# A change to a kernel

A Trainium2 kernel in raw Bass. Each change is traced through the code before it is run; then its result is given, and at the end why.

## The inputs

The reference program's inputs, by name, type and shape:

~~~text
x: float32 [2, 512, 512]
ctx_2048: float32 [2, 1024, 512]
mask_BxS2_bk0: bool [2, 1024]
mask_BxS2_ff1: float32 [2, 1024]
L0_attn_Wq: float32 [512, 512]
L0_attn_Wk: float32 [512, 512]
L0_attn_Wv: float32 [512, 512]
L0_attn_Wo: float32 [512, 512]
L0_ffn_gate_weight: float32 [16, 512]
L0_ffn_e_score_correction_bias: float32 [16]
L0_ffn_gate_proj: float32 [16, 352, 512]
L0_ffn_up_proj: float32 [16, 352, 512]
L0_ffn_down_proj: float32 [16, 512, 352]
L0_ffn_shared_gate_w: float32 [704, 512]
L0_ffn_shared_up_w: float32 [704, 512]
L0_ffn_shared_down_w: float32 [512, 704]
L1_attn_w_in: float32 [3072, 512]
L1_attn_w_out: float32 [512, 2048]
L1_attn_rms_w: float32 [512]
L1_xattn_Wq: float32 [512, 512]
L1_xattn_bq: float32 [512]
L1_xattn_Wk: float32 [512, 512]
L1_xattn_bk: float32 [512]
L1_xattn_Wv: float32 [512, 512]
L1_xattn_bv: float32 [512]
L1_xattn_Wqf: float32 [64, 32]
L1_xattn_Wkf: float32 [64, 32]
L1_xattn_Wo: float32 [512, 512]
L1_xattn_bo: float32 [512]
L1_ffn_w_shared1: float32 [512, 352]
L1_ffn_w_shared2: float32 [352, 512]
L1_ffn_w1: float32 [8, 512, 352]
L1_ffn_w2: float32 [8, 352, 512]
L1_ffn_w_router: float32 [512, 8]
~~~

## The kernel

This version passes the check below. Parts that the changes do not touch are left out, as marked.

~~~python
from contextlib import ExitStack
import concourse.bass as bass
from concourse import mybir
F32 = mybir.dt.float32
F32R = mybir.dt.float32r
BF16 = mybir.dt.bfloat16
U8 = mybir.dt.uint8
ALU = mybir.AluOpType
ACT = mybir.ActivationFunctionType
AX = mybir.AxisListType
P = 128
B, T, D = 2, 512, 512
NTOK = B * T
NT = NTOK // P
TT = T // P
KD = D // P
SC = 1024
CT = SC // P
INNER = 352
ITILES = [(0, 128), (128, 128), (256, 96)]
LN_EPS, RMS_EPS = 1e-5, 1e-6
MASKED = -1e30
SEM_START = 16384
class Mark:
    def __init__(self, sem, value, loop, back=0):
        self.sem, self.value, self.loop, self.back = sem, value, loop, back
class Loop:
    def __init__(self, n, start):
        self.n, self.start, self.per, self.index, self.over = n, start, {}, None, False
class Queue:
    ENGINES = ("pe", "act", "dve", "pool")
    def __init__(self, nc, sems):
        self.nc, self.sems = nc, sems
        self.engines = {"pe": nc.tensor, "act": nc.scalar, "dve": nc.vector, "pool": nc.gpsimd,
                        "sp": nc.sync}
        self.count = {s: 0 for s in sems}
        self.notes = {}
        self.loop_ = None
        self.dry = False
        self.seen = {e: {} for e in self.engines}
        for s in self.ENGINES:
            nc.sync.sem_inc(sems[s], SEM_START)
            self.count[s] = SEM_START
    def note(self, key, *marks):
        self.notes[key] = tuple(marks)
    def at(self, key):
        return self.notes.get(key, ())
    def _value(self, m):
        if m.loop is None:
            return m.value, None
        lp = m.loop
        if lp.over or m.back and lp is not self.loop_:
            return lp.start[m.sem] + (lp.n - 1) * lp.per.get(m.sem, 0) + m.value, None
        return lp.start[m.sem] + m.value - m.back * lp.per.get(m.sem, 0), lp
    def wait(self, eng, *marks):
        if self.dry:
            return
        most = {}
        for m in marks:
            v, lp = self._value(m)
            key = (m.sem, lp)
            most[key] = max(most.get(key, 0), v)
        for (s, lp), v in most.items():
            if self.seen[eng].get((s, lp), -1) >= v:
                continue
            self.seen[eng][(s, lp)] = v
            per = lp.per.get(s, 0) if lp else 0
            assert v > 0, (s, v)
            self.engines[eng].wait_ge(self.sems[s], lp.index * per + v if per else v)
            if per and eng in ("sp", "pool"):
                self.engines[eng].sem_inc(self.sems["passed"], 1)
    def op(self, eng, make, *waits, sem=None, by=1):
        sem = sem or eng
        if not self.dry:
            self.wait(eng, *waits)
            make(self.engines[eng]).then_inc(self.sems[sem], by)
        self.count[sem] += by
        base = self.loop_.start[sem] if self.loop_ else 0
        return Mark(sem, self.count[sem] - base, self.loop_)
    def quiet(self, eng, make, *waits):
        if not self.dry:
            self.wait(eng, *waits)
            make(self.engines[eng])
    def load(self, sem, make, *waits):
        return self.op("sp", make, *waits, sem=sem, by=16)
    def loop(self, n, body):
        lp = Loop(n, dict(self.count))
        before = dict(self.notes)
        self.loop_, self.dry = lp, True
        body(0)
        lp.per = {s: self.count[s] - lp.start[s] for s in self.count}
        ended = self.notes
        self.count = dict(lp.start)
        self.dry = False
        self.notes = dict(before)
        for k, marks in ended.items():
            back = tuple(Mark(m.sem, m.value, lp, 1) for m in marks if m.loop is lp)
            if back:
                self.notes[k] = before.get(k, ()) + back
        with self.nc.Fori(0, n) as i:
            lp.index = i
            body(i)
        assert all(self.count[s] - lp.start[s] == lp.per[s] for s in self.count)
        lp.over, self.loop_ = True, None
        self.count = {s: lp.start[s] + n * lp.per[s] for s in self.count}
        for seen in self.seen.values():
            for s, of in list(seen):
                if of is lp:
                    del seen[(s, of)]
    def fence(self):
        self.wait("sp", *[Mark(s, v, None) for s, v in self.count.items() if v and s != "fence"])
        told = self.op("sp", lambda e: e.nop(), sem="fence")
        for e in self.engines:
            if e != "sp":
                self.wait(e, told)
        self.notes = {}
def program(nc, t):
    ctx = ExitStack()
    with ctx:
        sems = {s: ctx.enter_context(nc.semaphore(f"s_{s}")) for s in
                ("pe", "act", "dve", "pool", "x", "small", "w", "w2", "ctx", "out", "turn0", "turn1", "fence", "passed")}
        q = Queue(nc, sems)
        bank = [ctx.enter_context(nc.psum_tensor(f"bank{i}", [P, 512], F32)) for i in range(8)]
        def sb(name, shape, dt=F32, scope=ctx):
            return scope.enter_context(nc.sbuf_tensor(name, [P] + list(shape), dt))
        X = sb("X", [NT, D])
        YH, YL = sb("YH", [KD, NTOK], F32R), sb("YL", [KD, NTOK], F32R)
# ... lines 128 to 140 left out
        m2 = q.op("pool", lambda e: e.affine_select(
            out=causal[:, :], in_=causal[:, :], compare_op=ALU.is_ge, fill=MASKED, base=0,
            pattern=[[-1, P]], channel_multiplier=1), zero2)
        m3 = q.op("dve", lambda e: e.tensor_copy(identb[:, :], ident[:, :]), m1)
        q.wait("pe", m1, m2, m3)
        attention(k, "a0", t["a0_qkv"], t["a0_wo"], heads=4, qtiles=1, hd=32)
        memory_attention(k, t["ctxT"], t["ctx"], t["mem_mask"])
# ... lines 148 to 154 left out
        end = q.load("out", lambda e: e.dma_start(
            t["out"].rearrange("b (t p) d -> p (b t) d", p=P), X[:, :, :]), *q.at("x"))
        q.wait("sp", end)
        q.fence()
def split(q, eng, hi, lo, src, *waits, scale=None, bias=None):
    hi32 = hi.bitcast(F32)
    if bias is not None:
        m = q.op("act", lambda e: e.activation(hi, src, ACT.Identity, bias=bias), *waits)
        return q.op(eng, lambda e: e.scalar_tensor_tensor(
            out=lo, in0=src, scalar=bias, in1=hi32, op0=ALU.add, op1=ALU.subtract), m)
    if scale is not None:
        m = q.op("act", lambda e: e.activation(hi, src, ACT.Copy, scale=scale), *waits)
        return q.op(eng, lambda e: e.scalar_tensor_tensor(
            out=lo, in0=src, scalar=scale, in1=hi32, op0=ALU.mult, op1=ALU.subtract), m)
    m = q.op("act", lambda e: e.activation(hi, src, ACT.Copy), *waits)
    return q.op(eng, lambda e: e.tensor_tensor(lo, src, hi32, ALU.subtract), m)
def splits(q, eng, parts, *waits, scale=1.0):
    for hi, _, src in parts:
        m = q.op("act", lambda e: e.activation(hi, src, ACT.Copy, scale=scale), *waits)
    for hi, lo, src in parts:
        last = q.op(eng, lambda e: e.scalar_tensor_tensor(
            out=lo, in0=src, scalar=scale, in1=hi.bitcast(F32), op0=ALU.mult, op1=ALU.subtract), m)
    return last
def product(q, out, lhs, rhs, *waits, first=True, last=True, check=True):
    n = len(lhs)
    m = None
    for i, ((lh, ll), (rh, rl)) in enumerate(zip(lhs, rhs)):
        for j, (a, b) in enumerate(((lh, rh), (lh, rl), (ll, rh))):
            make = lambda e: e.matmul(out, a, b, start=first and i == 0 and j == 0,
                                      stop=last and i == n - 1 and j == 2,
                                      skip_group_check=not check)
            if i == n - 1 and j == 2:
                m = q.op("pe", make, *waits)
            else:
                q.quiet("pe", make, *waits)
            waits = ()
    return m
class NormBuffers:
    def __init__(self, k, scope, name, n, y=None, rms=False):
        sb = lambda nm, shape: k["sb"](f"{name}_{nm}", shape, F32, scope)
        self.stats, self.moments, self.var = sb("stats", [n, 6]), sb("moments", [n, 2]), sb("var", [n])
        self.root, self.inv, self.u = sb("root", [n]), sb("inv", [n]), sb("u", [n])
        self.y = [sb(f"y{i}", [D])[:, :] for i in range(min(n, 4))] if y is None else y
        if rms:
            self.w, self.ln, self.shift = sb("w", [KD]), sb("ln", [n]), sb("shift", [n])
def inverse_root(q, f, *waits):
    v, r, u = f.var[:, :], f.inv[:, :], f.u[:, :]
    m = q.op("act", lambda e: e.activation(f.root[:, :], v, ACT.Sqrt), *waits)
    m = q.op("dve", lambda e: e.reciprocal(r, f.root[:, :]), m)
    m = q.op("dve", lambda e: e.tensor_tensor(u, r, r, ALU.mult), m)
    m = q.op("dve", lambda e: e.tensor_tensor(u, u, v, ALU.mult), m)
    m = q.op("dve", lambda e: e.tensor_scalar(u, u, -0.5, 1.5, ALU.mult, ALU.add), m)
    return q.op("dve", lambda e: e.tensor_tensor(r, r, u, ALU.mult), m)
def norm(k, f, n, x, yh, yl, rms=None):
    q, bank, ident = k["q"], k["bank"], k["ident"]
    def stats(of, *waits):
        ms = [q.op("dve", lambda e: e.bn_stats(f.stats[:, i, :], of(i)), *waits) for i in range(n)]
        even, odd = f.stats[:, :, 1:3], f.stats[:, :, 4:6]
        dif, mean, var = f.u[:, :], f.moments[:, :, 0], f.moments[:, :, 1]
        m = q.op("dve", lambda e: e.tensor_tensor(f.moments[:, :, :], even, odd, ALU.add), ms[-1])
        d = q.op("dve", lambda e: e.tensor_tensor(dif, even[:, :, 0], odd[:, :, 0], ALU.subtract))
        v = q.op("dve", lambda e: e.tensor_scalar(var, var, 1.0 / D, None, ALU.mult), m)
        d = q.op("dve", lambda e: e.tensor_tensor(dif, dif, dif, ALU.mult), d)
        q.op("dve", lambda e: e.tensor_scalar(mean, mean, 0.5, None, ALU.mult))
        return q.op("dve", lambda e: e.scalar_tensor_tensor(
            out=var, in0=dif, scalar=0.25, in1=var, op0=ALU.mult, op1=ALU.add), d, v)
# ... lines 221 to 224 left out
    if rms is not None:
# ... lines 226 to 234 left out
        shifted = q.op("dve", lambda e: e.tensor_scalar(f.ln[:, :], f.ln[:, :], 1.0, None, ALU.add), m, neg)
        q.wait("act", got)
        q.wait("dve", got)
    slots = len(f.y)
    ys = []
    def centre(i):
        ys.append(q.op("dve", lambda e: e.tensor_scalar(f.y[i % slots], x(i), f.moments[:, i, 0:1],
                                                        f.inv[:, i:i + 1], ALU.subtract, ALU.mult),
                       m_inv, *q.at(f"ny{i % slots} read")))
# ... lines 244 to 246 left out
    last = None
# ... lines 248 to 275 left out
def attention(k, name, w_qkv, w_out, heads, qtiles, hd, rotary=None, rms=None):
    q, bank, X, YH, YL = k["q"], k["bank"], k["X"], k["YH"], k["YL"]
# ... lines 278 to 283 left out
    raw = sb("raw", [KD, max(cols, 512)])
    WH, WL = sb("WH", [qtiles + 3, KD, P], F32R), sb("WL", [qtiles + 3, KD, P], F32R)
    o_tile = lambda r: qtiles + 2 if r == 0 else r - 1
    QH, QL = sb("QH", [qtiles, NTOK], F32R), sb("QL", [qtiles, NTOK], F32R)
    KH, KL = sb("KH", [heads, NTOK], F32R), sb("KL", [heads, NTOK], F32R)
    VH, VL = sb("VH", [heads, NT, P], F32R), sb("VL", [heads, NT, P], F32R)
    SLOTS = 3
    E = [sb(f"E{i}", [1280]) for i in range(SLOTS)]
    PHL = sb("PHL", [4, 1280], F32R)
    PH, PL = [PHL[:, i, :] for i in range(2)], [PHL[:, 2 + i, :] for i in range(2)]
# ... lines 294 to 307 left out
    ym = q.at("y")
# ... lines 309 to 315 left out
    SR, TR, OB = 4, 3, 7
# ... lines 317 to 320 left out
    def body(j):
# ... lines 322 to 357 left out
        def projected(c, b):
            nonlocal n
            bk, n = n % 8, n + 1
            a = slice(b * T, b * T + T)
            m = product(q, bank[bk][:, :], [w(c, kk) for kk in range(KD)], [y(kk, a) for kk in range(KD)],
                        ready[c], *ym, *q.at(f"bank{bk} read"))
            q.note(f"W{c} read", m)
            return bk, m
        def tile(c):
            for b in range(B):
                bk, m = projected(c, b)
                a = slice(b * T, b * T + T)
                if c < qtiles:
                    done[c, b] = split(q, "dve", QH[:, c, a], QL[:, c, a], bank[bk][:, :], m,
                                       *q.at(f"Q{c} read"), scale=scale)
                else:
                    done[c, b] = splits(q, "dve", [(KH[ps, h, a], KL[ps, h, a], bank[bk][ps, :])
                                                   for h, ps in head_rows], m, *q.at("K read"))
                q.note(f"bank{bk} read", done[c, b])
        def tile_to_rotate(c):
            f = E[slot(c)]
            for b in range(B):
                bk, m = projected(c, b)
                m = q.op("act", lambda e: e.activation(f[:, b * T:b * T + T], bank[bk][:, :], ACT.Copy), m,
                         *q.at(f"E{slot(c)} read"))
                q.note(f"bank{bk} read", m)
            for x in range(4):
                turned[c] = q.load(f"turn{slot(c)}", lambda e: e.dma_start(
                    swapped[slot(c)][32 * x:32 * x + 32, :], f[32 * (x ^ 1):32 * (x ^ 1) + 32, 0:NTOK]),
                    m, *q.at(f"swapped{slot(c)} read"))
        def value_tile():
            for b in range(B):
                bk, m = projected(qtiles + 1, b)
                evac[b] = q.op("act", lambda e: e.activation(E[1][:, b * T:b * T + T], bank[bk][:, :], ACT.Copy),
                               m, *q.at("E1 read"))
                q.note(f"bank{bk} read", evac[b])
# ... lines 394 to 422 left out
        taken, wo = 0, []
        def ring():
            nonlocal taken
            taken += 1
            return (taken - 1) % SR
        o = lambda x, r: x[:, o_tile(r), :, :].rearrange("p k n -> p (k n)")
        def output_weights(r):
            wo.append(split(q, "pool", o(WH, r), o(WL, r), raw[:, r, 0:D], wo_in,
                            *q.at(f"W{o_tile(r)} read")))
            q.note("raw read", *wo)
        def output(g):
            bk = ring()
            a = slice(g * P, g * P + P)
            m = product(q, bank[bk][:, :], [(QH[:, r, a], QL[:, r, a]) for r in range(qtiles)],
                        [(o(WH, r), o(WL, r)) for r in range(qtiles)], *wo,
                        *[OUT[r, g // TT] for r in range(qtiles)], *q.at(f"bank{bk} read"))
            add = q.op("dve", lambda e: e.tensor_tensor(X[:, g, :], bank[bk][:, :], X[:, g, :],
                                                        ALU.add), m, *q.at("x"))
            q.note(f"bank{bk} read", add)
            return m, add
        def scores(n):
            b, r, h = jobs[n]
            for ci, chunk in enumerate(chunks):
                bk = sbank[n, ci] = ring()
                for i, off in chunk:
# ... lines 448 to 450 left out
                    product(q, bank[bk][:, off:off + w_], [(QH[:, r, qs], QL[:, r, qs])],
                            [(KH[:, h, ks], KL[:, h, ks])], done[r, b], done[qtiles, b],
                            *q.at(f"bank{bk} read"), last=False)
                    S[n, ci] = q.op("pe", lambda e: e.matmul(
                        bank[bk][:, off + i * P:off + w_], identb[:, :], causal[:, :],
# ... lines 456 to 471 left out
        def normalise(n):
            sl = (n + 1) % SLOTS
            m = q.op("dve", lambda e: e.reciprocal(inv[:, sl, :], total[:, sl, :]), *EX[n],
                     *NRM.get((n - SLOTS, 3), ()), *q.at(f"inv{sl} read"))
            for i in range(TT):
                a = slice(e_at[i], e_at[i] + P * (i + 1))
                NRM[n, i] = (q.op("pool", lambda e: e.tensor_scalar(
                    E[sl][:, a], E[sl][:, a], inv[:, sl, i:i + 1], 0.0, ALU.mult, ALU.add), m),)
            q.note(f"inv{sl} read", *NRM[n, 3])
        def transposes(n):
            sl = (n + 1) % SLOTS
            for ci, chunk in enumerate(tchunks):
# ... lines 484 to 492 left out
                a = slice(at, at + size)
                TP[n, ci] = split(q, "dve", PH[n % 2][:, a], PL[n % 2][:, a], bank[bk][:, 0:size],
                                  m, *q.at(f"P{n % 2} read"))
                q.note(f"bank{bk} read", TP[n, ci])
            q.note(f"E{sl} read", m)
        def values(n):
            b, r, h = jobs[n]
            for ci, chunk in enumerate(tchunks):
                for sblk, _ in chunk:
# ... lines 502 to 504 left out
                    m = product(q, bank[OB][:, sblk * P:T], [v], [(PH[n % 2][:, a], PL[n % 2][:, a])],
                                TP[n, ci], done["v", b], *(q.at("bank7 read") if h == 0 else ()),
                                first=h == 0 and sblk == 0, last=h == heads - 1 and ci == 2)
            q.note(f"P{n % 2} read", m)
            if h == heads - 1:
                a = slice(b * T, b * T + T)
                OUT[r, b] = split(q, "dve", QH[:, r, a], QL[:, r, a], bank[OB][:, :], m)
                q.note("bank7 read", OUT[r, b])
        J = len(jobs)
# ... lines 514 to 541 left out
def memory_attention(k, ctxT, ctx_rows, mask):
    q, bank, X, YH, YL = k["q"], k["bank"], k["X"], k["YH"], k["YL"]
# ... lines 544 to 549 left out
    CH, CL = sb("CH", [KD, SC], F32R), sb("CL", [KD, SC], F32R)
    RH, RL = sb("RH", [CT, D], F32R), sb("RL", [CT, D], F32R)
# ... lines 552 to 554 left out
    E = [sb(f"E{i}", [SC]) for i in range(2)]
    PH, PL = [sb(f"PH{i}", [SC], F32R) for i in range(2)], [sb(f"PL{i}", [SC], F32R) for i in range(2)]
    top, total = sb("top", [NT, 2]), sb("total", [NT, 2])
    nb, inv = sb("nb", [NT]), sb("inv", [NT])
    m_in = [q.load("small", lambda e: e.dma_start(
        ma[:, b, :], mask[b].rearrange("(a n) -> a n", a=1).broadcast_to([P, SC]))) for b in range(B)][-1]
    z = q.op("pool", lambda e: e.memset(ones[:, :], 0.0))
    z = q.op("pool", lambda e: e.memset(ones[0:1, :], 1.0), z)
    mm, vm, cm, rm = {}, {}, {}, {}
    def load_context(b):
        cl = [q.load(sem, lambda e: e.dma_start(craw[:, a, :], ctxT[b, :, a, :]), *q.at("craw read"))
              for sem, a in (("ctx", slice(0, 2)), ("w", slice(2, 4)))]
        rl = q.load("w2", lambda e: e.dma_start(rraw[:, :, :], ctx_rows[b]), *q.at("rraw read"))
        return cl, rl
    def masks(b):
        m = q.op("pool", lambda e: e.tensor_copy(mf[:, :], ma[:, b, :]), m_in, *q.at("mf read"))
        mm[b] = q.op("pool", lambda e: e.tensor_scalar(mb[:, b, :], mf[:, :], -MASKED, MASKED, ALU.mult,
                                                       ALU.add), m)
        return m
    def valid_(b, m):
        vm[b] = q.op("dve", lambda e: e.tensor_reduce(valid[:, b:b + 1], mf[:, :], AX.X, ALU.max), m)
        q.note("mf read", vm[b])
    def split_context(b, cl, engines):
        ms = []
        for kk in range(KD):
            ms.append(split(q, engines[kk], CH[:, kk, :], CL[:, kk, :], craw[:, kk, :], cl[kk // 2],
                            *q.at("C read")))
        q.note("craw read", *ms)
        cm[b] = ms
    def split_rows(b, rl):
        ms = [split(q, ("pool", "dve")[c % 2], RH[:, c, :], RL[:, c, :], rraw[:, c, :], rl, *q.at("R read"))
              for c in range(CT)]
        q.note("rraw read", *ms[-2:])
        rm[b] = ms[-2:]
    cl, rl = load_context(0)
    kept = masks(0)
    f = NormBuffers(k, s, "m_n", NT)
    split_context(0, cl, ["pool"] * KD)
    norm(k, f, NT, lambda i: X[:, i, :], YH, YL)
    ym = q.at("y")
    valid_(0, kept)
    EX, TP, IM = {}, {}, {}
    def scores(i):
        b = i // TT
        for h in range(2):
            bk = (2 * i + h) % 4
            a = slice(h * 512, h * 512 + 512)
            ts = slice(i * P, i * P + P)
            product(q, bank[bk][:, :], [(YH[:, kk, ts], YL[:, kk, ts]) for kk in range(KD)],
                    [(CH[:, kk, a], CL[:, kk, a]) for kk in range(KD)], *cm[b], *ym,
                    *q.at(f"bank{bk} read"), last=False)
            sm = q.op("pe", lambda e: e.matmul(bank[bk][:, :], ones[:, :], mb[:, b, a], start=False,
                                               stop=True), mm[b], z)
# ... lines 608 to 621 left out
    def transposes(i):
        for h in range(2):
# ... lines 624 to 629 left out
            a = slice(h * 512, h * 512 + 512)
            TP[i] = split(q, "dve", PH[i % 2][:, a], PL[i % 2][:, a], bank[bk][:, :], m,
                          *q.at(f"mP{i % 2} read"))
            q.note(f"bank{bk} read", TP[i])
# ... lines 634 to 672 left out
    s.close()
def router_ranks(q, sb, name, v, shape, top, *waits):
    n = shape[-1]
    before, ge = sb(f"{name}_before", shape), [sb(f"{name}_ge{i}", shape) for i in range(2)]
    m = q.op("dve", lambda e: e.memset(before[:, :, :], 0.0), *waits)
    yield
    for d in range(1, n):
        g = ge[d % 2][:, :, 0:n - d]
        m1 = q.op("dve", lambda e: e.tensor_tensor(g, v[:, :, 0:n - d], v[:, :, d:n], ALU.is_ge), m)
        yield
        m2 = q.op("dve", lambda e: e.tensor_tensor(before[:, :, d:n], before[:, :, d:n], g, ALU.subtract), m1)
        yield
        m = q.op("dve", lambda e: e.scalar_tensor_tensor(
            out=before[:, :, 0:n - d], in0=g, scalar=1.0, in1=before[:, :, 0:n - d], op0=ALU.subtract,
            op1=ALU.add), m2)
        yield
    m = q.op("dve", lambda e: e.tensor_scalar(before[:, :, :], before[:, :, :], 0.5 - top, None,
                                              ALU.is_ge), m)
    yield
    return before, m
def experts(k, name, w_up, w_down, routed, shared, gated, router, bias):
    q, bank, X, YH, YL = k["q"], k["bank"], k["X"], k["YH"], k["YL"]
    s = ExitStack()
    sb = lambda nm, shape, dt=F32: k["sb"](f"{name}_{nm}", shape, dt, s)
    E_ = routed + shared
    cols = INNER * (2 if gated else 1)
    raw, UH, UL = sb("raw", [KD, cols]), sb("UH", [KD, cols], F32R), sb("UL", [KD, cols], F32R)
    draw = sb("draw", [3, D])
    DH, DL = sb("DH", [3, D], F32R), sb("DL", [3, D], F32R)
    HH, HL = sb("HH", [3, NTOK], F32R), sb("HL", [3, NTOK], F32R)
# ... lines 703 to 705 left out
    f = NormBuffers(k, s, f"{name}_n", NT, [x[:, :] for x in act + hid])
    def weights(e_):
        up_in = q.load("w", lambda e: e.dma_start(raw[:, :, :], w_up[e_]), *q.at("raw read"))
        q.load("w2", lambda e: e.dma_start(
            draw[:, 0:2, :], w_down[e_, 0:256, :].rearrange("(k p) n -> p k n", p=P)), *q.at("draw read"))
        dn_in = q.load("w2", lambda e: e.dma_start(draw[0:96, 2, :], w_down[e_, 256:INNER, :]))
        if isinstance(e_, int):
            um = [split(q, ("dve", "pool")[kk % 2], UH[:, kk, :], UL[:, kk, :], raw[:, kk, :], up_in)
                  for kk in range(KD)]
        else:
            um = [split(q, "pool", UH[:, :, :], UL[:, :, :], raw[:, :, :], up_in, *q.at("U read"))]
        q.note("raw read", *um)
        split(q, "pool", DH[:, 0:2, :], DL[:, 0:2, :], draw[:, 0:2, :], dn_in, *q.at("D read"))
        dm = split(q, "pool", DH[0:96, 2, :], DL[0:96, 2, :], draw[0:96, 2, :], dn_in)
        q.note("draw read", dm)
        return um, dm
    norm(k, f, NT, lambda i: X[:, i, :], YH, YL)
    ym = q.at("y")
    for x in ("act0", "act1", "hid0", "hid1"):
        q.note(f"{x} read", *ym)
    q.wait("pe", *ym)
    routing = route(k, sb, name, router, bias, routed, shared, comb)
    def body(e_, aside=lambda: None):
        um, dm = weights(e_)
        first = isinstance(e_, int)
        if not first:
            cm = q.op("dve", lambda e: e.tensor_scalar(
                cw[:, :], comb[:, :, bass.ds(e_ - 1, 1)].rearrange("p t a -> p (t a)"), 1.0, None, ALU.mult),
                *q.at("x"))
        H = {}
        n = 0
        for b in range(B):
            ts = slice(b * T, b * T + T)
            y = [(YH[:, kk, ts], YL[:, kk, ts]) for kk in range(KD)]
            for it, (r0, rows) in enumerate(ITILES):
                gb, ub = (2 * n) % 4, (2 * n + 1) % 4
                sl = n % 2
                n += 1
                wt = lambda c: [(UH[:, kk, c:c + rows], UL[:, kk, c:c + rows]) for kk in range(KD)]
                gm = product(q, bank[gb][0:rows, :], wt(r0), y, *um, *q.at(f"bank{gb} read"))
                if gated:
                    pm = product(q, bank[ub][0:rows, :], wt(INNER + r0), y, *q.at(f"bank{ub} read"))
                else:
                    pm = gm
                am = q.op("act", lambda e: e.activation(act[sl][0:rows, :], bank[gb][0:rows, :],
                                                        ACT.Silu), gm, *q.at(f"act{sl} read"))
                q.note(f"bank{gb} read", am)
                src = act
                if gated:
                    am = q.op("dve", lambda e: e.tensor_tensor(
                        hid[sl][0:rows, :], bank[ub][0:rows, :], act[sl][0:rows, :], ALU.mult),
                        am, pm, *q.at(f"hid{sl} read"))
                    q.note(f"bank{ub} read", am)
                    q.note(f"act{sl} read", am)
                    src = hid
                H[it, b] = split(q, "dve", HH[0:rows, it, ts], HL[0:rows, it, ts],
                                 src[sl][0:rows, :], am, *q.at(f"H{b} read"))
                q.note(f"{'hid' if gated else 'act'}{sl} read", H[it, b])
                aside()
        q.note("U read", pm)
        for g in range(NT):
# ... lines 767 to 774 left out
            else:
                add = q.op("dve", lambda e: e.scalar_tensor_tensor(
                    out=X[:, g, :], in0=bank[bk][:, :], scalar=cw[:, g:g + 1], in1=X[:, g, :],
                    op0=ALU.mult, op1=ALU.add), m, cm)
            aside()
            q.note(f"bank{bk} read", add)
# ... lines 781 to 790 left out
def route(k, sb, name, router, bias, routed, shared, comb):
    q, bank, YH, YL = k["q"], k["bank"], k["YH"], k["YL"]
    R = routed
    raw = sb("rw", [KD, R])
    RH, RL = sb("rh", [KD, R], F32R), sb("rl", [KD, R], F32R)
    lt = sb("lt", [NTOK])
    sc = sb("sc", [NT, R])
    den = sb("den", [NT])
    got = q.load("small", lambda e: e.dma_start(raw[:, :, :], router.rearrange("(k p) n -> p k n", p=P)))
    m = split(q, "dve", RH[:, :, :], RL[:, :, :], raw[:, :, :], got)
    for b in range(B):
        a = slice(b * T, b * T + T)
        lm = product(q, bank[4 + b][0:R, :], [(RH[:, kk, :], RL[:, kk, :]) for kk in range(KD)],
                     [(YH[:, kk, a], YL[:, kk, a]) for kk in range(KD)], m)
        m2 = q.op("act", lambda e: e.activation(lt[0:R, a], bank[4 + b][0:R, :], ACT.Copy), lm)
        q.note(f"bank{4 + b} read", m2)
    yield
    for g in range(NT):
        m = q.op("pe", lambda e: e.transpose(bank[6][:, g * R:(g + 1) * R], lt[0:R, g * P:(g + 1) * P],
                                             k["ident"][0:R, 0:R]), m2)
    logits = sb("lg", [NT, R])[:, :, :]
    m = q.op("dve", lambda e: e.tensor_copy(logits, bank[6][:, 0:NT * R].rearrange("p (t r) -> p t r", r=R)), m)
    q.note("bank6 read", m)
    yield
    if bias is not None:
        G, TOPG, TOPK, FACTOR = 4, 2, 6, 2.5
        S_ = R // G
        bs, ch = sb("bs", [R]), sb("ch", [NT, R])
        pair, gs, gt = sb("pair", [NT * G, 6]), sb("gs", [NT, G]), sb("gt", [NT * G, S_])
        bm = q.load("turn0", lambda e: e.dma_start(
            bs[:, :], bias.rearrange("(a n) -> a n", a=1).broadcast_to([P, R])))
        sm = q.op("act", lambda e: e.activation(sc[:, :, :], logits, ACT.Sigmoid), m)
# ... lines 823 to 827 left out
        at = 0
# ... lines 829 to 844 left out
    else:
        TOPK, FACTOR = 2, 1.0
# ... lines 847 to 865 left out
        m = q.op("dve", lambda e: e.tensor_scalar(den[:, :], den[:, :], 1e-20, None, ALU.add), m)
        yield
    m = q.op("dve", lambda e: e.reciprocal(den[:, :], den[:, :]), m)
    yield
    if FACTOR != 1.0:
        m = q.op("dve", lambda e: e.tensor_scalar(den[:, :], den[:, :], FACTOR, None, ALU.mult), m)
        yield
    m = q.op("dve", lambda e: e.tensor_tensor(
        comb[:, :, shared - 1:shared - 1 + R], sc[:, :, :],
        den[:, :].rearrange("p (t a) -> p t a", a=1).broadcast_to([P, NT, R]), ALU.mult), m)
    yield
    if shared > 1:
        q.op("dve", lambda e: e.memset(comb[:, :, 0:shared - 1], 1.0))
def linear_attention(k, t):
    q, bank, X, YH, YL = k["q"], k["bank"], k["X"], k["YH"], k["YL"]
    ident = k["ident"]
    HN, HD, FD = 16, 32, 64
    G = P // HD
    VA = HD + 1
    NP_ = HN // 2
    s = ExitStack()
    sb = lambda nm, shape, dt=F32: k["sb"](f"lin_{nm}", shape, dt, s)
    raw = sb("raw", [KD, D])
    W1, W2 = ((sb(f"W{i}H", [KD, D], F32R), sb(f"W{i}L", [KD, D], F32R)) for i in (1, 2))
    W = {"k": W1, "v": W2, "q": W1, "o": W2}
    FR = [sb(f"FR{i}", [G * FD]) for i in range(2)]
    F = {w: (sb(f"F{w}H", [G * FD], F32R), sb(f"F{w}L", [G * FD], F32R)) for w in "qk"}
    bq, bk, bv, bo = sb("bq", [KD]), sb("bk", [KD]), sb("bv", [D]), sb("bo", [D])
    am = sb("am", [CT])
    craw = sb("craw", [KD, 512])
    CH, CL = sb("CH", [KD, SC], F32R), sb("CL", [KD, SC], F32R)
    KH, KL = sb("KH", [KD, T], F32R), sb("KL", [KD, T], F32R)
    kf = sb("kf", [HN * FD])
    kfH, kfL = ([sb(f"kf{x}{i}", [HN * FD], F32R) for i in range(2)] for x in "HL")
    v = sb("v", [HN, VA])
    vHL = [sb(f"vHL{i}", [2, HN, VA], F32R) for i in range(2)]
    acc, zero = sb("acc", [B * NP_, 2, 2 * VA]), sb("zero", [D])
    zerob = sb("zerob", [3 * 4 * VA], BF16)
    pairs = {5: (0, 1, 2), 6: (3, 4, 5), 7: (6, 7)}
    kvH, kvL = sb("kvH", [B * NP_, 2 * VA], F32R), sb("kvL", [B * NP_, 2 * VA], F32R)
    qfH, qfL = (c[:, :, :].rearrange("p k (a t) -> p (k a) t", t=T) for c in (CH, CL))
    den = sb("den", [2, HN])
    o = [kf[:, i * D:(i + 1) * D] for i in range(2)]
    oH, oL = ([x[0][:, i * D:(i + 1) * D].rearrange("p (c t) -> p c t", c=KD) for i in range(2)] for x in (kfH, kfL))
    f = NormBuffers(k, s, "lin_n", NT, [kf[:, i * D:(i + 1) * D] for i in range(2)] + [bo[:, :], zero[:, :]])
    def weights(x, eng, *free):
        m = q.load("w", lambda e: e.dma_start(
            raw[:, :, :], t[f"l_{x}"].rearrange("(k p) n -> p k n", p=P)), *q.at("raw read"))
        for kk in range(KD):
            m2 = split(q, eng, W[x][0][:, kk, :], W[x][1][:, kk, :], raw[:, kk, :], m, *free)
        q.note("raw read", m2)
        return m2
    w = lambda x, kk, a: (W[x][0][:, kk, a], W[x][1][:, kk, a])
    q.load("small", lambda e: e.dma_start(bq[:, :], t["l_bq"]))
    q.load("small", lambda e: e.dma_start(bk[:, :], t["l_bk"]))
    everywhere = lambda to, of, *waits: q.load("small", lambda e: e.dma_start(
        to[:, :], t[of].rearrange("(a n) -> a n", a=1).broadcast_to([P, D])), *waits)
    small = everywhere(bv, "l_bv")
    fr = {}
    for i, x in enumerate("kq"):
        m = q.op("pool", lambda e: e.memset(FR[i][:, :], 0.0))
        for g in range(G):
            fr[x] = q.load(("w2", "turn0")[i], lambda e: e.dma_start(
                FR[i][g * HD:(g + 1) * HD, g * FD:(g + 1) * FD], t[f"l_{x}f"]), m)
    q.op("pool", lambda e: e.memset(v[:, :, HD:VA], 1.0))
    z = q.op("pool", lambda e: e.memset(zerob[:, :], 0.0))
    for kv in (kvH, kvL):
        kvz = q.op("pool", lambda e: e.memset(kv[:, :, :].bitcast(F32), 0.0))
    for i, x in enumerate("kq"):
        fs = split(q, "pool", F[x][0][:, :], F[x][1][:, :], FR[i][:, :], fr[x])
    for e_ in ("act", "dve", "pe", "pool"):
        q.wait(e_, small, z, kvz, fs)
    wk = weights("k", "pool")
    norm(k, f, NT, lambda i: X[:, i, :], YH, YL)
    q.note("kf read", *q.at("y"))
    bo_in = everywhere(bo, "l_bo", *q.at("y"))
    z = q.op("pool", lambda e: e.memset(zero[:, :], 0.0), *q.at("y"))
    q.wait("dve", bo_in, z)
    wv = weights("v", "dve")
    def keys_values(b):
        small = q.load("small", lambda e: e.dma_start(am[:, :], t["l_mask"][b]), *q.at("am read"))
        vm, fm, km = {}, {}, {}
        def context(h):
            hs = slice(h * 512, h * 512 + 512)
            m = q.load("ctx", lambda e: e.dma_start(craw[:, :, :], t["ctxT"][b, :, :, hs]), *q.at("craw read"))
            ms = []
            for kk in range(KD):
                cm = split(q, ("dve", "pool")[kk % 2], CH[:, kk, hs], CL[:, kk, hs], craw[:, kk, :], m, *q.at(f"C{h} read"))
                ms.append(cm)
            q.note("craw read", *ms[-2:])
            return ms[-2:]
        def keys(h):
            hs = slice(h * 512, h * 512 + 512)
            for c in range(KD):
                m = product(q, bank[c][:, :], [w("k", kk, slice(c * P, c * P + P)) for kk in range(KD)],
                            [(CH[:, kk, hs], CL[:, kk, hs]) for kk in range(KD)], wk, *cm[h],
                            *q.at(f"bank{c} read"))
                km[c] = split(q, "dve", KH[:, c, :], KL[:, c, :], bank[c][:, :], m, *q.at("K read"),
                              bias=bk[:, c:c + 1])
                q.note(f"bank{c} read", km[c])
        def values_and_features(i):
            a = slice(i * P, i * P + P)
            ka = slice(i % 4 * P, i % 4 * P + P)
            r = 4
            m = product(q, bank[r][:, :], [(CH[:, kk, a], CL[:, kk, a]) for kk in range(KD)],
                        [w("v", kk, slice(0, D)) for kk in range(KD)], wv, *cm[i // 4], *q.at(f"bank{r} read"))
            if i % 4 == 3:
                q.note(f"C{i // 4} read", m)
            added = q.op("dve", lambda e: e.tensor_tensor(
                v[:, :, 0:HD], bank[r][:, :].rearrange("p (h e) -> p h e", e=HD),
                bv[:, :].rearrange("p (h e) -> p h e", e=HD), ALU.add), m, *q.at("v read"))
            q.note(f"bank{r} read", added)
            kfm = []
            for c in range(2):
                r = (2 * i + c) % 4
                for d in range(2):
                    m = product(q, bank[r][:, d * 256:(d + 1) * 256],
                                [(KH[:, 2 * c + d, ka], KL[:, 2 * c + d, ka])],
                                [(F["k"][0][:, :], F["k"][1][:, :])], km[2 * c + d], *q.at(f"bank{r} read"))
                fs = slice(c * 512, c * 512 + 512)
                kfm.append(q.op("dve", lambda e: e.tensor_scalar(
                    kf[:, fs], bank[r][:, :], 0.0, am[:, i:i + 1], ALU.max, ALU.mult), m, small,
                    *q.at("kf read")))
                q.note(f"bank{r} read", kfm[-1])
            q.note("K read", m)
            vm[i] = split(q, "dve", vHL[i % 2][:, 0, :, :], vHL[i % 2][:, 1, :, :], v[:, :, :], added,
                          *q.at(f"kv{i % 2} read"))
            q.note("v read", vm[i])
            for c in range(2):
                fs = slice(c * 512, c * 512 + 512)
                fm[i] = split(q, "dve", kfH[i % 2][:, fs], kfL[i % 2][:, fs], kf[:, fs], kfm[c],
                              *q.at(f"kv{i % 2} read"))
            q.note("kf read", fm[i])
        def contract(i):
            for r, ps in pairs.items():
                n = len(ps) * 4 * VA
                nothing = lambda e, at: e.matmul(bank[r][:, 0:n], k["identb"][:, :], zerob[:, 0:n],
                                                 start=at == "start", stop=at == "stop")
                if i == 0:
                    q.quiet("pe", lambda e: nothing(e, "start"), *q.at(f"bank{r} read"))
                for d, p_ in enumerate(ps):
                    fs = slice(p_ * P, p_ * P + P)
                    at = d * 4 * VA
                    both = vHL[i % 2][:, :, 2 * p_:2 * p_ + 2, :].rearrange("p x h e -> p x (h e)")
                    q.quiet("pe", lambda e: e.matmul(
                        bank[r][:, at:at + 4 * VA], kfH[i % 2][:, fs], both, start=False, stop=False,
                        skip_group_check=True), fm[i], vm[i])
                    m = q.op("pe", lambda e: e.matmul(
                        bank[r][:, at:at + 2 * VA], kfL[i % 2][:, fs], both[:, 0, :], start=False, stop=False,
                        skip_group_check=True))
                if i == CT - 1:
                    m = q.op("pe", lambda e: nothing(e, "stop"))
                    m2 = q.op("dve", lambda e: e.tensor_tensor(
                        acc[:, bass.ds(b * NP_ + ps[0], len(ps)), :, :].rearrange("p a x e -> p (a x e)"),
                        bank[r][:, 0:n], zero[:, 0:n], ALU.add), m)
                    q.note(f"bank{r} read", m2)
                    q.note("acc", m2)
            q.note(f"kv{i % 2} read", m)
        cm = {0: context(0)}
        for i in range(CT):
            if i == 2:
                cm[1] = context(1)
            if i % 4 == 0:
                keys(i // 4)
            values_and_features(i)
            if i >= 1:
                contract(i - 1)
        contract(CT - 1)
        q.note("am read", *q.at("kf read"))
    q.loop(B, keys_values)
    last = q.at("K read") + q.at("kv0 read") + q.at("kv1 read")
    wq = weights("q", "dve", *last)
    both = q.op("dve", lambda e: e.tensor_tensor(acc[:, :, 0, :], acc[:, :, 0, :], acc[:, :, 1, :], ALU.add),
                *q.at("acc"))
    for h in range(2):
        ps, es = slice(h * FD, (h + 1) * FD), slice(h * VA, (h + 1) * VA)
        kvm = split(q, "dve", kvH[ps, :, es], kvL[ps, :, es], acc[ps, :, 0, es], both)
    wo = weights("o", "pool", *last)
    ym = q.at("y")
    for e_ in ("act", "dve", "pe"):
        q.wait(e_, *last)
    def queries(b):
        QH, QL = KH, KL
        qm, pm, num, tr = {}, {}, {}, {}
        def query(c):
            r = c % 2
            m = product(q, bank[r][:, :], [w("q", kk, slice(c * P, c * P + P)) for kk in range(KD)],
                        [(YH[:, kk, bass.ds(b * T, T)], YL[:, kk, bass.ds(b * T, T)]) for kk in range(KD)],
                        wq, *ym, *q.at(f"bank{r} read"))
            qm[c] = split(q, "dve", QH[:, c, :], QL[:, c, :], bank[r][:, :], m, *q.at("Q read"),
                          bias=bq[:, c:c + 1])
            q.note(f"bank{r} read", qm[c])
        def features(c):
            for d in range(2):
                p_ = 2 * c + d
                r = 2 + p_ % 2
                m = product(q, bank[r][:, :], [(F["q"][0][:, d * P:(d + 1) * P], F["q"][1][:, d * P:(d + 1) * P])],
                            [(QH[:, c, :], QL[:, c, :])], qm[c], *q.at(f"bank{r} read"))
                hi = q.op("act", lambda e: e.activation(qfH[:, p_, :], bank[r][:, :], ACT.Relu), m,
                          *q.at("qf read"))
                pm[p_] = q.op("dve", lambda e: e.scalar_tensor_tensor(
                    out=qfL[:, p_, :], in0=bank[r][:, :], scalar=0.0, in1=qfH[:, p_, :].bitcast(F32),
                    op0=ALU.max, op1=ALU.subtract), hi)
                q.note(f"bank{r} read", pm[p_])
            if c == KD - 1:
                q.note("Q read", m)
        def readout(i):
            a = slice(i * P, i * P + P)
            for c in range(2):
                r = (4, 5, 6, 7)[(2 * i + c) % 4]
                for d in range(4):
                    p_ = 4 * c + d
                    m = product(q, bank[r][:, d * 2 * VA:(d + 1) * 2 * VA], [(qfH[:, p_, a], qfL[:, p_, a])],
                                [tuple(x[:, bass.ds(b * NP_ + p_, 1), :].rearrange("p a e -> p (a e)")
                                       for x in (kvH, kvL))], pm[p_], kvm, *q.at(f"bank{r} read"))
                hs = slice(8 * c, 8 * c + 8)
                nu = bank[r][:, 0:8 * VA].rearrange("p (h e) -> p h e", e=VA)
                dh = den[:, i % 2, hs]
                m1 = q.op("dve", lambda e: e.tensor_scalar(dh, nu[:, :, HD], 1e-8, None, ALU.add), m)
                m1 = q.op("dve", lambda e: e.reciprocal(dh, dh), m1)
                num[i] = q.op("dve", lambda e: e.tensor_tensor(
                    o[i % 2][:, 8 * c * HD:8 * (c + 1) * HD].rearrange("p (h e) -> p h e", e=HD), nu[:, :, 0:HD],
                    dh.rearrange("p (h a) -> p h a", a=1).broadcast_to([P, 8, HD]), ALU.mult), m1,
                    *q.at(f"o{i % 2} read"))
                q.note(f"bank{r} read", num[i])
            if i == TT - 1:
                q.note("qf read", m)
        def transposed(i):
            r = i % 2
            for c in range(KD):
                m = q.op("pe", lambda e: e.transpose(bank[r][:, c * P:(c + 1) * P], o[i % 2][:, c * P:(c + 1) * P],
                                                     ident[:, :]), num[i], *q.at(f"bank{r} read"))
            q.note(f"o{i % 2} read", m)
            tr[i] = split(q, "dve", oH[i % 2], oL[i % 2], bank[r][:, :].rearrange("p (c t) -> p c t", c=KD), m,
                          *q.at(f"oH{i % 2} read"))
            q.note(f"bank{r} read", tr[i])
        def project(i):
            r = 2 + i % 2
            m = product(q, bank[r][:, :], [(oH[i % 2][:, c, :], oL[i % 2][:, c, :]) for c in range(KD)],
                        [w("o", c, slice(0, D)) for c in range(KD)], tr[i], wo, *q.at(f"bank{r} read"))
            q.note(f"oH{i % 2} read", m)
            xs = X[:, bass.ds(b * TT + i, 1), :].rearrange("p a d -> p (a d)")
            x1 = q.op("dve", lambda e: e.tensor_tensor(xs, bank[r][:, :], xs, ALU.add), m)
            q.note(f"bank{r} read", x1)
            q.note("x", q.op("dve", lambda e: e.tensor_tensor(xs, xs, bo[:, :], ALU.add), x1))
        for c in range(KD + 1):
            if c < KD:
                query(c)
            if c >= 1:
                features(c - 1)
        for i in range(TT + 2):
            if i < TT:
                readout(i)
            if 1 <= i <= TT:
                transposed(i - 1)
            if i >= 2:
                project(i - 2)
    q.loop(B, queries)
    q.fence()
    s.close()
_OUT = [((B, T, D), "float32")]
def _laid_out(i):
    import numpy as np
    c = np.ascontiguousarray
    def by_rows(w):
        return w.reshape(KD, P, -1).transpose(1, 0, 2)
    def qkv(wq, wk, wv):
        return c(np.stack([np.concatenate([by_rows(x) for x in parts], axis=2) for parts in zip(wq, wk, wv)]))
    a = {}
    a["x"] = i["x"]
    ctx = i["ctx_2048"]
    a["ctxT"] = c(ctx.transpose(0, 2, 1).reshape(B, KD, P, SC).transpose(0, 2, 1, 3))
    a["ctx"] = c(ctx.reshape(B, CT, P, D).transpose(0, 2, 1, 3))
    a["mem_mask"] = i["mask_BxS2_bk0"]
    cut = [slice(j * P, j * P + P) for j in range(4)]
    q, kk, v, o = (i[f"L0_attn_W{x}"].T for x in "qkvo")
    a["a0_qkv"] = qkv([q[:, s] for s in cut], [kk[:, s] for s in cut], [v[:, s] for s in cut])
    a["a0_wo"] = c(np.stack([o[s][:, None] for s in cut]))
    w = i["L1_attn_w_in"].T
    q = w[:, :2048].reshape(D, 4, 2, 4, 64).transpose(1, 0, 3, 2, 4).reshape(4, D, 512)
    kk, v = w[:, 2048:2560], w[:, 2560:]
    a["a1_qkv"] = qkv(list(q), [kk[:, s] for s in cut], [v[:, s] for s in cut])
    o = i["L1_attn_w_out"].T.reshape(4, 2, 4, 64, D).transpose(0, 1, 3, 2, 4)
    a["a1_wo"] = c(o.reshape(4, P, 4, D))
    a["rms_w"] = i["L1_attn_rms_w"].reshape(KD, P).T
# ... lines 1151 to 1153 left out
    a["rotary"] = np.stack([np.tile(co, (4, 1)), np.concatenate([-si, si, -si, si])], axis=1)
# ... lines 1155 to 1172 left out
    for x in "qk":
        a[f"l_b{x}"] = a[f"l_b{x}"].reshape(KD, P).T
    a["l_mask"] = i["mask_BxS2_ff1"].reshape(B, CT, P).transpose(0, 2, 1)
    return {n: c(x) for n, x in a.items()}
def kernel(**inputs):
    import numpy as np
    import concourse.bacc as bacc
    from concourse.bass_utils import run_bass_kernel_spmd
    nc = bacc.Bacc("TRN2", target_bir_lowering=False, num_devices=1)
    arrays = _laid_out({n: np.asarray(x) for n, x in inputs.items()})
    t = {n: nc.dram_tensor(n, x.shape, mybir.dt.from_np(x.dtype), kind="ExternalInput").ap()
         for n, x in arrays.items()}
    t["out"] = nc.dram_tensor("out", _OUT[0][0], F32, kind="ExternalOutput").ap()
    program(nc, t)
    r = run_bass_kernel_spmd(nc, [arrays], core_ids=[0])
    return r.results[0]["out"]
~~~

## The check

Each version is built for the chip and then run in the instruction-level simulator with its race detector on. The run must end, and the outputs must be finite and agree with the reference within bounds. A version can fail by a data race, a semaphore race, a deadlock, NaN or inf, wrong values, a read of memory that it has not written, or a refusal by the build. The simulator fills memory that was never written with NaN and refuses most reads of bytes that still belong to an earlier tile. The race detector takes semaphore waits and drains, with what follows from them, as order. Queue order serves between TensorE's matmuls and transposes, except in the row-tile case below; on another engine it does not order a compute instruction's write after an earlier compute instruction's read, whatever the distance. It also counts as data races, when nothing orders them, two engines on one PSUM bank and 32-partition quadrant, reads included; two matmuls from different row tiles of one tiling mode into one bank and quadrant; and two Pool instructions in which different Q7 cores both read or both write the same 16 partitions, the cores being counted from each operand's start partition. A wait on an engine's compute instruction covers its earlier compute instructions. Most reads of SBUF or PSUM bytes last written under another tensor's name are refused, padding included.

## Change 1, to the kernel above

~~~diff
--- before.py
+++ after.py
@@ -908,19 +908,21 @@
     o = [kf[:, i * D:(i + 1) * D] for i in range(2)]
     oH, oL = ([x[0][:, i * D:(i + 1) * D].rearrange("p (c t) -> p c t", c=KD) for i in range(2)] for x in (kfH, kfL))
     f = NormBuffers(k, s, "lin_n", NT, [kf[:, i * D:(i + 1) * D] for i in range(2)] + [bo[:, :], zero[:, :]])
-    def weights(x, eng, *free):
-        m = q.load("w", lambda e: e.dma_start(
+    def load_weights(x):
+        return q.load("w", lambda e: e.dma_start(
             raw[:, :, :], t[f"l_{x}"].rearrange("(k p) n -> p k n", p=P)), *q.at("raw read"))
-        for kk in range(KD):
-            m2 = split(q, eng, W[x][0][:, kk, :], W[x][1][:, kk, :], raw[:, kk, :], m, *free)
-        q.note("raw read", m2)
-        return m2
+    def split_weights(x, loaded, *free):
+        ms = [split(q, ("dve", "pool")[kk % 2], W[x][0][:, kk, :], W[x][1][:, kk, :], raw[:, kk, :], loaded, *free)
+              for kk in range(KD)]
+        q.note("raw read", *ms[-2:])
+        return ms[-2:]
     w = lambda x, kk, a: (W[x][0][:, kk, a], W[x][1][:, kk, a])
+    wk_in = load_weights("k")
     q.load("small", lambda e: e.dma_start(bq[:, :], t["l_bq"]))
     q.load("small", lambda e: e.dma_start(bk[:, :], t["l_bk"]))
-    everywhere = lambda to, of, *waits: q.load("small", lambda e: e.dma_start(
+    everywhere = lambda sem, to, of, *waits: q.load(sem, lambda e: e.dma_start(
         to[:, :], t[of].rearrange("(a n) -> a n", a=1).broadcast_to([P, D])), *waits)
-    small = everywhere(bv, "l_bv")
+    small = everywhere("small", bv, "l_bv")
     fr = {}
     for i, x in enumerate("kq"):
         m = q.op("pool", lambda e: e.memset(FR[i][:, :], 0.0))
@@ -935,15 +937,14 @@
         fs = split(q, "pool", F[x][0][:, :], F[x][1][:, :], FR[i][:, :], fr[x])
     for e_ in ("act", "dve", "pe", "pool"):
         q.wait(e_, small, z, kvz, fs)
-    wk = weights("k", "pool")
+    wk = split_weights("k", wk_in)
+    wv_in = load_weights("v")
     norm(k, f, NT, lambda i: X[:, i, :], YH, YL)
     q.note("kf read", *q.at("y"))
-    bo_in = everywhere(bo, "l_bo", *q.at("y"))
     z = q.op("pool", lambda e: e.memset(zero[:, :], 0.0), *q.at("y"))
-    q.wait("dve", bo_in, z)
-    wv = weights("v", "dve")
+    q.wait("dve", z)
+    wv = split_weights("v", wv_in)
     def keys_values(b):
-        small = q.load("small", lambda e: e.dma_start(am[:, :], t["l_mask"][b]), *q.at("am read"))
         vm, fm, km = {}, {}, {}
         def context(h):
             hs = slice(h * 512, h * 512 + 512)
@@ -958,19 +959,21 @@
             hs = slice(h * 512, h * 512 + 512)
             for c in range(KD):
                 m = product(q, bank[c][:, :], [w("k", kk, slice(c * P, c * P + P)) for kk in range(KD)],
-                            [(CH[:, kk, hs], CL[:, kk, hs]) for kk in range(KD)], wk, *cm[h],
+                            [(CH[:, kk, hs], CL[:, kk, hs]) for kk in range(KD)], *wk, *cm[h],
                             *q.at(f"bank{c} read"))
                 km[c] = split(q, "dve", KH[:, c, :], KL[:, c, :], bank[c][:, :], m, *q.at("K read"),
                               bias=bk[:, c:c + 1])
                 q.note(f"bank{c} read", km[c])
+            q.note("W1 read", m)
         def values_and_features(i):
             a = slice(i * P, i * P + P)
             ka = slice(i % 4 * P, i % 4 * P + P)
             r = 4
             m = product(q, bank[r][:, :], [(CH[:, kk, a], CL[:, kk, a]) for kk in range(KD)],
-                        [w("v", kk, slice(0, D)) for kk in range(KD)], wv, *cm[i // 4], *q.at(f"bank{r} read"))
+                        [w("v", kk, slice(0, D)) for kk in range(KD)], *wv, *cm[i // 4], *q.at(f"bank{r} read"))
             if i % 4 == 3:
                 q.note(f"C{i // 4} read", m)
+            q.note("W2 read", m)
             added = q.op("dve", lambda e: e.tensor_tensor(
                 v[:, :, 0:HD], bank[r][:, :].rearrange("p (h e) -> p h e", e=HD),
                 bv[:, :].rearrange("p (h e) -> p h e", e=HD), ALU.add), m, *q.at("v read"))
@@ -1022,6 +1025,7 @@
                     q.note("acc", m2)
             q.note(f"kv{i % 2} read", m)
         cm = {0: context(0)}
+        small = q.load("small", lambda e: e.dma_start(am[:, :], t["l_mask"][b]), *q.at("am read"))
         for i in range(CT):
             if i == 2:
                 cm[1] = context(1)
@@ -1033,17 +1037,19 @@
         contract(CT - 1)
         q.note("am read", *q.at("kf read"))
     q.loop(B, keys_values)
+    bo_in = everywhere("turn1", bo, "l_bo", *q.at("y"))
+    wq = split_weights("q", load_weights("q"), *q.at("W1 read"))
+    wo = split_weights("o", load_weights("o"), *q.at("W2 read"))
     last = q.at("K read") + q.at("kv0 read") + q.at("kv1 read")
-    wq = weights("q", "dve", *last)
     both = q.op("dve", lambda e: e.tensor_tensor(acc[:, :, 0, :], acc[:, :, 0, :], acc[:, :, 1, :], ALU.add),
                 *q.at("acc"))
     for h in range(2):
         ps, es = slice(h * FD, (h + 1) * FD), slice(h * VA, (h + 1) * VA)
         kvm = split(q, "dve", kvH[ps, :, es], kvL[ps, :, es], acc[ps, :, 0, es], both)
-    wo = weights("o", "pool", *last)
     ym = q.at("y")
     for e_ in ("act", "dve", "pe"):
         q.wait(e_, *last)
+    q.wait("dve", bo_in)
     def queries(b):
         QH, QL = KH, KL
         qm, pm, num, tr = {}, {}, {}, {}
@@ -1051,7 +1057,7 @@
             r = c % 2
             m = product(q, bank[r][:, :], [w("q", kk, slice(c * P, c * P + P)) for kk in range(KD)],
                         [(YH[:, kk, bass.ds(b * T, T)], YL[:, kk, bass.ds(b * T, T)]) for kk in range(KD)],
-                        wq, *ym, *q.at(f"bank{r} read"))
+                        *wq, *ym, *q.at(f"bank{r} read"))
             qm[c] = split(q, "dve", QH[:, c, :], QL[:, c, :], bank[r][:, :], m, *q.at("Q read"),
                           bias=bq[:, c:c + 1])
             q.note(f"bank{r} read", qm[c])
@@ -1102,7 +1108,7 @@
         def project(i):
             r = 2 + i % 2
             m = product(q, bank[r][:, :], [(oH[i % 2][:, c, :], oL[i % 2][:, c, :]) for c in range(KD)],
-                        [w("o", c, slice(0, D)) for c in range(KD)], tr[i], wo, *q.at(f"bank{r} read"))
+                        [w("o", c, slice(0, D)) for c in range(KD)], tr[i], *wo, *q.at(f"bank{r} read"))
             q.note(f"oH{i % 2} read", m)
             xs = X[:, bass.ds(b * TT + i, 1), :].rearrange("p a d -> p (a d)")
             x1 = q.op("dve", lambda e: e.tensor_tensor(xs, bank[r][:, :], xs, ALU.add), m)
~~~

### Trace

1. The hunks in order.
   - `weights` is divided into `load_weights(x)` (SP, semaphore `w`, buffer `raw`) and `split_weights(x, loaded, *free)` (ACT high halves, DVE/Pool alternating low halves; returns two marks).
   - `wk_in` is issued first. `everywhere` gains a semaphore argument.
   - The k split and the v load now precede `norm`. `bo_in` leaves this place, DVE waits for `z` only, and v is split after `norm`.
   - The `am` load leaves the head of `keys_values`.
   - `keys` takes `*wk` and notes `W1 read`; `values_and_features` takes `*wv` and notes `W2 read`.
   - The `am` load returns after `context(0)`.
   - After the loop: `bo` on `turn1`, q and o loaded and split behind the W notes, the old `wq`/`wo` removed, `q.wait("dve", bo_in)` added.
   - `query` takes `*wq`, `project` takes `*wo`.

2. Names and arity. Is any old call left? The four uses of `weights("k"|"v"|"q"|"o")` are all replaced. `everywhere` has two calls, with `"small"` and `"turn1"`, and both are in `sems`. Every use of a returned list is starred: `*wk`, `*wv`, `*wq`, `*wo`. In `keys_values`, `small` is assigned after `context(0)`. `context` does not use it, and the first user, `values_and_features(0)`, comes later. No name is unbound.

3. Do two marks cover the four splits? For kk=0..3 the engines are dve, pool, dve, pool. `ms[-2:]` is DVE's kk=2 and Pool's kk=3. A wait on DVE kk=2 covers DVE kk=0, and through its own wait ACT 0..2; Pool kk=3 covers Pool kk=1 and ACT 3. PE's wait therefore orders all of WH and WL. The same two marks serve as `raw read`, covering both low-half readers and ACT. Closed by `return ms[-2:]` with the alternating tuple.

4. `raw` and `w` over four loads. Call the count before them W.
   - k: SP issues, `w` reaches W+16; ACT waits W+16, and DVE/Pool wait ACT.
   - v: SP first waits `raw read` from k, so ACT has passed its wait before the increments toward W+32 start, and every reader of `raw` is finished.
   - q: issued after the loop. `raw read` was set outside the loop, so `loop` keeps it with `loop=None`; SP waits v's splits, then W+48.
   - o: waits q's splits, then W+64.
   No wait can be met by a later load's partial increments.

5. First load, `wk_in`, now ahead of `bq`. Could the address still be in use by the previous layer? The deciding lines in `program` and at the end of `attention` are partly left out. In the printed code the `bq` load and the Pool memset of `FR` start with no wait either, and the old `raw` load stood behind only that unguarded memset. The move removes no wait on an earlier layer.

6. `norm` now runs beside the v DMA into `raw`. Its y slots are two halves of `kf`, `bo` and `zero`; none is `raw`, `W1` or `W2`. The k split writes fresh W1, and k's low halves on DVE precede norm's statistics without shared bytes. v's split fills W2, which nobody has read. No overlap appears.

7. `small`. bq, bk and bv give S+48, awaited by act, dve, pe and pool. Previously `bo` came next, behind `y`; now the next increment is `am`. Can it meet a pending wait for S+48? ACT, DVE and Pool passed it before the k split, which SP awaited through `raw read`. PE is the doubtful one.
   - In trip 0, SP's `am read` is a back mark on DVE. After `fm[7]` the body has only three DVE ops, the `acc` adds of `contract(7)`, so the value is start−3.
   - Before the loop the last two DVE ops are v's kk=0 and kk=2, so start−3 is the second-last DVE op of `norm`, whose tail is partly left out.
   - With four slots and n=8, `centre` waits `ny... read` from the fifth tile on, and that read is PE's. A DVE op that near the end follows a PE transpose, which follows PE's `small` wait on PE's in-order stream.
   The increment is ordered after that wait.

8. `am` inside the loop. Trip 0: ctx half 0, then `am`, then ctx half 1. Trip 1: SP waits the previous `fm[7]`, after DVE's `kfm` reads of `am`, then loads. DVE's wait is start + 16·(index+1), and its trip-0 wait is past by then. Can SP block for ever? The `am read` wait depends on DVE finishing trip 0, and that trip's ctx loads are already issued. Trip 1's ctx half 0 now goes earlier, still behind its own `craw read`; its splits wait `C0 read`, from PE. There is no cycle.

9. PE in the loop waits DVE and Pool for `wk` and `wv` with `loop=None`, so these are fixed values at or below the loop's start counts and monotonic. They are emitted inside the body and hold on both trips.

10. `W1 read` after the loop. `keys` runs at i=0 and i=4; the surviving mark is the c=3 product of `keys(1)`. `_value` with `lp.over` gives start + (2−1)·per + value, the last trip. ACT waits it before overwriting W1H. DVE/Pool write W1L after ACT's instruction, and that chain carries PE's completion. `W2 read` is from i=7, the last reader of v weights, likewise. The old `last` was a later PE point but is not needed for these bytes, since `contract` reads neither `W1` nor `W2`.

11. Removed waits: `*last` on the q and o splits. Queries overwrite K, C (as qf), `kf` (as o) and kfH/kfL (as oH/oL). `q.wait(e_, *last)` for act, dve and pe remains ahead of them, with `kv1 read` being PE's `contract(7)`. Pool no longer receives `last`, but its only later writes are W lows. `kvH`/`kvL` splits still wait `both`, which waits `acc`.

12. `bo` was norm slot 2. Its DMA waits `q.at("y")`, a `loop=None` note surviving the loop, the same guard as before. `zero` is still awaited by DVE before the `acc` adds. The reader of `bo`, the final add in `project`, is on DVE, which waits `bo_in` before the query loop. `turn1` has only this load in the layer, and `count` carries its earlier total. Does anyone read `bo` in between? Nothing in `keys_values` does. The written bytes reach their reader.

13. Legality. Pool splits of SBUF fp32 into F32R already occur in `context`; all new Pool operands are SBUF, which respects the Trainium skill's "PSUM — Partial Sum Buffer" rule that GpSimd cannot touch PSUM. Both inputs of each split start at partition 0. No buffer or bank is added.

14. Weighing. The riskiest new access is q's split into W1 while PE may still be contracting; `q.at("W1 read")`, resolved to the second trip, closes it. Next is the `am` increment against PE's `small` wait, closed in step 7 with some reliance on norm's slot waits. No fault was found; the forecast is that the version passes.

Verdict before the run: it passes the check (chance of passing: 90 in 100).

### Result

The version passed the check.

## Why change 1 passed

A near version failed with a semaphore race:

~~~text
SemaphoreRace: DVE (I-7461) waits for semaphore $105 s_small >= 160, which can be met by SP (I-7320) (incremented it to 160) and also by SP (I-8344) (incremented it to 176): on hardware the wait may pass after either.
~~~

From that version to this one:

~~~diff
--- before.py
+++ after.py
@@ -921,7 +921,7 @@
     q.load("small", lambda e: e.dma_start(bq[:, :], t["l_bq"]))
     q.load("small", lambda e: e.dma_start(bk[:, :], t["l_bk"]))
-    everywhere = lambda to, of, *waits: q.load("small", lambda e: e.dma_start(
+    everywhere = lambda sem, to, of, *waits: q.load(sem, lambda e: e.dma_start(
         to[:, :], t[of].rearrange("(a n) -> a n", a=1).broadcast_to([P, D])), *waits)
-    small = everywhere(bv, "l_bv")
+    small = everywhere("small", bv, "l_bv")
     fr = {}
     for i, x in enumerate("kq"):
@@ -1038,5 +1038,5 @@
         q.note("am read", *q.at("kf read"))
     q.loop(B, keys_values)
-    bo_in = everywhere(bo, "l_bo", *q.at("y"))
+    bo_in = everywhere("turn1", bo, "l_bo", *q.at("y"))
     wq = split_weights("q", load_weights("q"), *q.at("W1 read"))
     wo = split_weights("o", load_weights("o"), *q.at("W2 read"))
~~~

The easiest place to break was the post-loop load of `bo`. The printed line `bo_in = everywhere("turn1", bo, "l_bo", *q.at("y"))` keeps it right.

The near version put that load on `small`. Its only data wait, `q.at("y")`, was met before the loop. In the last trip SP issues the `am` load on `small`, and its remaining context load waits only for splits of `context(0)`. DVE and Pool do those splits before the `kfm` operations that wait for `am`. SP can therefore issue `bo` while DVE has still to pass its `am` wait.

The message fits. DVE (I-7461) is likely the `am` wait for 160, SP (I-7320) the `am` load, and SP (I-8344) the `bo` load reaching 176; the message names no buffers.

The deciding rule is in the message: a wait that a later increment can meet as well as the intended one is a race, unless that increment is ordered after the wait or after the increments that the wait counted. The Trainium skill, "DMA: Bandwidth & Descriptors", gives the chip's side: with two DMAs in flight on one semaphore, early engine completions of the later one can fill the count before the earlier has landed.

In the starting kernel `bo` also used `small`. It was issued before the loop, and `q.wait("dve", bo_in, z)` stood before every `am` wait. In the passing version no later increment of `small` follows the last `am` load within this layer, and `turn1` carries one load there.

The trace in hindsight. One sentence rests on too little: step 5 ends with "The move removes no wait on an earlier layer", but the old `raw` load came after SP had waited for the `FR` memsets, and a wait on a Pool instruction covers Pool's earlier ones; step 5 did not weigh that. Step 12 decided the matter with "`turn1` has only this load in the layer", but it never asked what `small` would have done there. Steps 7 and 8 tested `small` only for the `am` increments.

Recounted, step 7's numbers hold: three `acc` adds follow `fm[7]`, so the first-trip wait is start−3, and the two DVE splits of v put it at the second-last DVE operation before them. That this belongs to `norm`'s tail, and that `ny... read` is PE's, rested on left-out lines. Step 5 also left the end of the previous layer unseen. The pass settles both doubts for the simulator only.

To carry over. When a load is moved past a loop that loads on the same semaphore, check that its issue is ordered after every wait on the loop's last load, or after that load's completion; a wait on older data does neither, while a semaphore with no other load in flight avoids the question.
